# A change to a kernel

A Trainium2 kernel in raw Bass. Each change is traced through the code before it is run; then its result is given, and at the end why.

## The inputs

From the reference program:

~~~python
kernel_name = 'mk_macaron_d1_jaxref_r4_f051a0'
_drawn_inputs = setup_inputs
def setup_inputs(seed: int=0):
    np.random.seed(seed)
    _w = jnp.asarray
    def _L0_attn_setup():
        import jax, jax.numpy as jnp
        import numpy as np
        B, T, D = (2, 512, 512)
        QH, KVH = (16, 4)
        HD = D // QH
        def rotate_half(x):
            d = x.shape[-1] // 2
            return jnp.concatenate([-x[..., d:], x[..., :d]], axis=-1)
        def rope_tables(head_dim, seq_len, theta=10000.0):
            freqs = 1.0 / theta ** (jnp.arange(0, head_dim, 2, dtype=jnp.float32) / head_dim)
            t = jnp.arange(seq_len, dtype=jnp.float32)
            ang = t[:, None] * freqs[None, :]
            cos = jnp.tile(jnp.cos(ang), (1, 2))
            sin = jnp.tile(jnp.sin(ang), (1, 2))
            return (cos, sin)
        def apply_rope(x, cos, sin):
            c = cos[None, None, :, :]
            s = sin[None, None, :, :]
            return x * c + rotate_half(x) * s
        key = jax.random.key(seed)
        kx, kq, kk, kv, ko = jax.random.split(key, 5)
        scale = D ** (-0.5)
        return {'x': jax.random.normal(kx, (B, T, D), dtype=jnp.float32), 'wq': jax.random.normal(kq, (D, D), dtype=jnp.float32) * scale, 'wk': jax.random.normal(kk, (D, KVH * HD), dtype=jnp.float32) * scale, 'wv': jax.random.normal(kv, (D, KVH * HD), dtype=jnp.float32) * scale, 'wo': jax.random.normal(ko, (D, D), dtype=jnp.float32) * scale}
    _L0_attn_in = _L0_attn_setup()
    def _L0_ffn_setup():
        import jax, jax.numpy as jnp
        import numpy as np
        N_EXPERTS = 8
        TOP_K = 2
        D_MODEL = 512
        D_FF = 256
        BATCH, SEQ = (2, 512)
        def _trunc_normal(key, shape, fan_in):
            std = jnp.sqrt(1.0 / 3.0) / jnp.sqrt(float(fan_in))
            return jax.random.truncated_normal(key, -2.0, 2.0, shape, dtype=jnp.float32) * std
        key = jax.random.key(seed)
        kx, kr, k1, k2, k3 = jax.random.split(key, 5)
        x = jax.random.normal(kx, (BATCH, SEQ, D_MODEL), dtype=jnp.float32)
        router_w = jax.random.uniform(kr, (N_EXPERTS, D_MODEL), dtype=jnp.float32, minval=-1.0, maxval=1.0) / jnp.sqrt(float(D_MODEL))
        w1 = _trunc_normal(k1, (N_EXPERTS, D_MODEL, D_FF), D_MODEL)
        w2 = _trunc_normal(k2, (N_EXPERTS, D_MODEL, D_FF), D_MODEL)
        w3 = _trunc_normal(k3, (N_EXPERTS, D_FF, D_MODEL), D_FF)
        return {'x': x, 'router_w': router_w, 'w1': w1, 'w2': w2, 'w3': w3}
    _L0_ffn_in = _L0_ffn_setup()
    _d = {'L0_attn_x': _L0_attn_in['x'], 'L0_attn_wq': _L0_attn_in['wq'], 'L0_attn_wk': _L0_attn_in['wk'], 'L0_attn_wv': _L0_attn_in['wv'], 'L0_attn_wo': _L0_attn_in['wo'], 'L0_ffn_router_w': _L0_ffn_in['router_w'], 'L0_ffn_w1': _L0_ffn_in['w1'], 'L0_ffn_w2': _L0_ffn_in['w2'], 'L0_ffn_w3': _L0_ffn_in['w3']}
    _x0 = _d['L0_attn_x']
    _d['L0_attn_x'] = jax.random.normal(jax.random.fold_in(jax.random.key(seed), 1), (1, 2048, 512), dtype=_x0.dtype)
    del _x0
    return _d
def setup_inputs(seed=0):
    import zlib
    import numpy as np
    out = dict(_drawn_inputs(seed))
    spreads = {}
    factors = {}
    for name, (base, spread) in spreads.items():
        noise = np.random.default_rng([zlib.crc32(name.encode()), seed]).standard_normal(out[name].shape)
        drawn = base * np.exp(spread * noise) if base else spread * noise
        out[name] = jnp.asarray(drawn.astype(out[name].dtype))
    for name, factor in factors.items():
        out[name] = (out[name] * factor).astype(out[name].dtype)
    return out
~~~

## The kernel

This version passes the check below. Parts that the changes do not touch are left out, as marked.

~~~python
from contextlib import ExitStack
import concourse.bass as bass
from concourse import mybir
P = 128
T = 2048
D = 512
NT = T // P
NE = 8
FF = 256
NJ = 39
QH = 16
HD = 32
KVH = 4
NB = 4
BQ = 512
NG = 4
KT = 4 * NB
# ... lines 18 to 31 left out
C_TOK = C_IOTAJ + NJ * NE
# ... lines 33 to 65 left out
class Area:
    def __init__(self, nc, at, end):
        self.nc, self.at, self.end = nc, at, end
    def __call__(self, name, shape, dt=F32):
# ... lines 70 to 72 left out
        t = self.nc.alloc_sbuf_tensor_at(name, shape, dt, offset=self.at)
        self.at += -(-n // 32) * 32
        assert self.at <= self.end, (name, self.at, self.end)
        return t
class Ring:
# ... lines 78 to 80 left out
    def set_banks(self, ids, at=0):
        self.ids, self.n = ids, at
# ... lines 83 to 89 left out
def bk(g, i):
    return g.bank[i // 2][:, i % 2, :]
def router_memory(f, area, small, nx):
    R = Box()
    R.f, R.nx = f, nx
    R.XN = area(f"XN{f}", [P, 4 * nx, D])
    R.xT = area(f"xT{f}", [P, 4, D])
    R.st = small(f"st{f}", [P, 4, 6])
    R.mv = small(f"mv{f}", [P, 4, 2])
# ... lines 99 to 102 left out
def weight_memory(nc, f, at_hi, at_up, at_down):
    W = Box()
# ... lines 105 to 139 left out
    r.DW = small(f"DW{f}", [P, NJ])
    return r
def expert_memory(nc, f):
    x = Box()
    t = Area(nc, E_BIG, KEEP)
    x.XG = t(f"XG{f}", [P, NG, D])
    x.XH = t(f"XH{f}", [P, D], F32R)
    x.XL = t(f"XL{f}", [P, D], F32R)
    x.G1 = t(f"G1{f}", [P, FF])
    x.GG = t(f"GG{f}", [P, FF])
    x.GH = t(f"GH{f}", [P, FF], F32R)
    x.GL = t(f"GL{f}", [P, FF], F32R)
    x.DH = t(f"DH{f}", [P, 2, D], F32R)
    x.DL = t(f"DL{f}", [P, 2, D], F32R)
    x.Y = t(f"Y{f}", [P, 3, D])
    return x
def memory(nc, ctx, g):
    ctx.enter_context(nc.sbuf_tensor("fence", [P, (END - BASE) // 4 - 8], F32))
    keep = Area(nc, KEEP, END)
    g.Kc = keep("K", [P, C_PAD + 2])
    g.KB = keep("KB", [P, CBW], BF16)
    g.RT = keep("RT", [P, 4 * HD])
    g.PM = keep("PM", [P, 2, 16, 4])
    g.NM = keep("NM", [P, 16])
    g.M2 = keep("M2", [P, 4, 2, 4], F32R)
    g.mT = nc.alloc_sbuf_tensor_at("mT", [8, BQ], F32R, offset=keep.at)
    g.SM = keep("SM", [P, BQ])
    g.ones = keep("ones", [P, HD])
    g.ident = g.Kc[:, C_ID:C_ID + P]
    low = Area(nc, Q0, Q2)
    g.X = low("X0", [P, NT, D])
    g.R0 = router_memory(0, low, low, 2)
    g.W = [weight_memory(nc, 0, Q0, Q2, A_K), weight_memory(nc, 1, Q3, Q1, Q0)]
    g.r = [route_memory(nc, f) for f in range(2)]
    g.x = [expert_memory(nc, f) for f in range(2)]
    g.Qs = [nc.alloc_sbuf_tensor_at(f"Qs{b}", [P, QH, BQ], F32R, offset=Q0 + 32 * KB1 * b) for b in range(NB)]
    g.Ks = nc.alloc_sbuf_tensor_at("Ks", [P, KVH, T], F32R, offset=A_K)
    g.V = nc.alloc_sbuf_tensor_at("V", [P, NT, P], F32, offset=A_V)
# ... lines 178 to 191 stand in the diff
    p.WH = late("WQH", [P, 4, 768], F32R)
    p.WL = late("WQL", [P, 4, 768], F32R)
    p.XH = late("XHA", [P, 2, D], F32R)
    p.XL = late("XLA", [P, 2, D], F32R)
    a = g.a = Box()
    t = Area(nc, A_T, KEEP)
    a.P4 = [t(f"P4{i}", [P, 4, BQ]) for i in range(2)]
    ot0 = t("OT0", [P, 4, BQ])
    a.WO = t("WO", [P, 4, D])
    a.R = t("R", [P, 4, 4])
    low = Area(nc, Q0, Q1)
    a.XO = low("XO", [P, 4, D])
    a.OTs = [ot0, low("OT1", [P, 4, BQ])]
    g.R1 = router_memory(1, low, t, 1)
    big = Area(nc, Q1, Q2)
    a.P4 += [big(f"P4{i}", [P, 4, BQ]) for i in range(2, 4)]
    a.CH = [big(f"CH{i}", [P, 4, BQ]) for i in range(2)]
def dve_stats(g, R, x4, c):
    ins = g.nc.vector.bn_stats(R.st[:, c, :], x4[:, c, :])
    ins.then_inc(g.dv.sem, 1)
    g.dv.up()
def dve_solve(g, R, c0, c1, k):
    s, dve, dv, sm = g.s, g.nc.vector, g.dv, R.sm
    dve.wait_ge(dv.sem, dv.n)
    for c in range(c0, c1):
        dve.bn_aggr(R.mv[:, c, :], R.st[:, c, :]).then_inc(dv.sem, 1)
        dv.up()
    var, sd, y, t = (sm[:, j, c0:c1] for j in range(4))
    dve.wait_ge(dv.sem, dv.n)
    dve.tensor_scalar(var, R.mv[:, c0:c1, 1], 1e-5, None, ALU.add).then_inc(s(f"var{R.f}"), 1)
    dve.wait_ge(s(f"sd{R.f}"), k + 1)
    dve_newton(g, var, sd, y, t)
def dve_newton(g, var, sd, y, t):
    dve, dv = g.nc.vector, g.dv
    dve.reciprocal(y, sd).then_inc(dv.sem, 1)
    dve.wait_ge(dv.sem, dv.up())
    dve.tensor_tensor(t, y, y, ALU.mult).then_inc(dv.sem, 1)
    dve.wait_ge(dv.sem, dv.up())
    dve.tensor_tensor(t, t, var, ALU.mult).then_inc(dv.sem, 1)
    dve.wait_ge(dv.sem, dv.up())
    dve.tensor_scalar(t, t, -0.5, 1.5, ALU.mult, ALU.add).then_inc(dv.sem, 1)
# ... lines 233 to 239 left out
def dve_room(g, R, q):
    s, dve, old = g.s, g.nc.vector, q - R.nx
    if old >= 0:
        dve.wait_ge(s(f"xst{R.f}_{old % R.nx}"), 16 * (old // R.nx + 1))
        bank, use = g.ring.where[("turn", R.f, 4 * old + 3)]
        dve.wait_ge(s(f"full{bank}"), use + 1)
def dve_scale(g, R, q, x4, c):
    o = 4 * q % (4 * R.nx)
    g.nc.vector.tensor_scalar(R.XN[:, o + c, :], x4[:, c, :], R.mv[:, c, 0:1], R.sm[:, 2, c:c + 1],
                              ALU.subtract, ALU.mult).then_inc(g.s(f"xn{R.f}"), 1)
def sp_store_xn(g, R, q):
    s, sp = g.s, g.nc.sync
    o = 4 * q % (4 * R.nx)
    sp.wait_ge(s(f"xn{R.f}"), 4 * q + 4)
    sp.dma_start(g.xnd[R.f][512 * q:512 * q + 512, :].rearrange("(i p) d -> p i d", p=P),
                 R.XN[:, o:o + 4, :]).then_inc(s(f"xst{R.f}_{q % R.nx}"), 16)
# ... lines 256 to 260 left out
def pe_turn(g, R, i):
# ... lines 262 to 266 left out
    for k in range(4):
        ins = pe.transpose(bk(g, bank)[:, k * P:k * P + P], R.XN[:, i % (4 * R.nx), k * P:k * P + P], g.ident)
    ins.then_inc(s(f"full{bank}"), 1)
def act_turn(g, R, i):
# ... lines 271 to 276 left out
    act.copy(R.xT[:, i % 4, :], bk(g, bank)).then_inc(s(f"free{bank}"), 1)
def pe_logits(g, R, q):
# ... lines 279 to 282 left out
    for c0, c1, k in [(0, 3, k) for k in range(4)] + [(3, 4, k) for k in range(4)]:
# ... lines 284 to 287 left out
        for c in range(c0, c1):
            ins = pe.matmul(bk(g, bank)[32 * c:32 * c + 32, 0:P], g.RT[:, k * HD:k * HD + HD],
                            R.xT[:, c, k * P:k * P + P], start=(k == 0), stop=(k == 3))
    ins.then_inc(s(f"full{bank}"), 1)
def dve_logits(g, R, q):
# ... lines 293 to 295 left out
    dve.tensor_copy(R.xT[:, 0, 0:P], bk(g, bank)[:, 0:P]).then_inc(s(f"free{bank}"), 1)
def pe_best(g, R, q):
# ... lines 298 to 301 left out
    pe.transpose(bk(g, bank)[:, 0:P], R.xT[:, 0, 0:P], g.ident).then_inc(s(f"full{bank}"), 1)
# ... lines 303 to 311 left out
        ins = dve.max_index(R.I8[:, 4 * q + c, :], R.M8[:, 4 * q + c, :], bk(g, bank)[:, 32 * c:32 * c + NE])
# ... lines 313 to 319 left out
def sp_first(g):
    s, sp, d = g.s, g.nc.sync, g.d
    x = d["L0_attn_x"].rearrange("b t d -> (b t) d")
    for q in range(4):
        if q:
            sp.dma_start(g.X[:, 4 * q:4 * q + 4, :],
                         x[512 * q:512 * q + 512, :].rearrange("(i p) d -> p i d", p=P)).then_inc(s(f"x{q}"), 16)
        else:
            for i in range(4):
                sp.dma_start(g.X[:, i, :], x[P * i:P * i + P, :]).then_inc(s(f"x0_{i}"), 16)
# ... lines 330 to 337 left out
def pool_first(g):
# ... lines 339 to 342 left out
    for e in range(4):
        pool_low(g, 0, e)
# ... lines 345 to 361 left out
def dve_first(g):
    s, dve, R = g.s, g.nc.vector, g.R0
    for q in range(5):
        if q < 4:
            x4 = g.X[:, 4 * q:4 * q + 4, :]
            for c in range(4):
                if q == 0:
                    dve.wait_ge(s(f"x0_{c}"), 16)
                elif c == 0:
# ... lines 371 to 380 left out
def load_up(g, f, eng, lo, hi):
    for e in ORDER[f][lo:hi]:
        for h, w in enumerate((g.d["L0_ffn_w1"], g.d["L0_ffn_w2"])):
            eng.dma_start(
                g.W[f].WR[:, e * 2048:e * 2048 + 2048].rearrange("p (k h f) -> p k h f", k=4, h=2)[:, :, h, :],
                w[e].rearrange("(k p) f -> p k f", p=P)).then_inc(g.s(f"up{f}_{e}"), 16)
# ... lines 387 to 390 left out
def act_high(g, f, i):
    s, act, e = g.s, g.nc.scalar, ORDER[f][i]
    c = slice(e * 2048, e * 2048 + 2048)
    act.wait_ge(s(f"up{f}_{e}"), 32)
    act.copy(g.W[f].WH[:, c], g.W[f].WR[:, c]).then_inc(s(f"hi{f}"), 1)
# ... lines 396 to 399 left out
def pool_low(g, f, i):
    s, pool = g.s, g.nc.gpsimd
    pool.wait_ge(s(f"hi{f}"), i + 1)
    low_part(g, f, i, pool).then_inc(s(f"lop{f}"), 1)
def dve_low(g, f, i):
    s, dve = g.s, g.nc.vector
    dve.wait_ge(s(f"hi{f}"), i + 1)
    low_part(g, f, i, dve).then_inc(s(f"lov{f}"), 1)
def dve_route(g, f, R, low_in_between):
# ... lines 409 to 423 left out
    dve.tensor_tensor(r.A[:], r.OH[:, 0, :, :], r.OH[:, 1, :, :], ALU.add).then_inc(rt.sem, 1)
# ... lines 425 to 429 left out
    dve.tensor_reduce(r.tl[:], r.cm[:], AX.X, ALU.add).then_inc(rt.sem, 1)
# ... lines 431 to 434 left out
    dve.tensor_reduce(r.ba[:], r.c8[:], AX.X, ALU.add).then_inc(rt.sem, 1)
    dve.wait_ge(rt.sem, rt.up())
    dve.wait_ge(s(f"rank{f}"), 1)
    dve.scalar_tensor_tensor(
        out=r.SL[:], in0=r.ba[:].unsqueeze(1).to_broadcast([P, NT, NE]), scalar=128.0,
        in1=bk(g, 0)[:, 0:P].rearrange("p (i e) -> p i e", e=NE), op0=ALU.mult, op1=ALU.add).then_inc(rt.sem, 1)
# ... lines 441 to 445 left out
    dve.tensor_reduce(r.SF[:].rearrange("p (k i) -> p k i", k=2), r.OH[:], AX.X, ALU.add).then_inc(rt.sem, 1)
# ... lines 447 to 455 left out
    dve.tensor_scalar(r.wd[:, 2, :], r.wd[:, 1, :], 1.0, None, ALU.add).then_inc(rt.sem, 1)
# ... lines 457 to 465 left out
    def tok(h):
        at = C_TOK + (NT * h if f == 0 else 0)
        return K[:, at:at + NT]
# ... lines 469 to 484 left out
    dve.tensor_tensor(r.en[:], r.ba[:], r.tl[:], ALU.add).then_inc(rt.sem, 1)
# ... lines 486 to 489 left out
    dve.tensor_reduce(r.EF[:], r.cj[:], AX.X, ALU.add).then_inc(rt.sem, 1)
# ... lines 491 to 502 left out
    else:
        dve.tensor_scalar(r.TD[:], ps[:, 2 * NJ:3 * NJ], g.Kc[:, C_PAD + 1:C_PAD + 2], g.Kc[:, C_PAD:C_PAD + 1],
                          ALU.mult, ALU.add).then_inc(rt.sem, 1)
    dve.wait_ge(rt.sem, rt.up())
    if f == 0:
        dve.tensor_copy(r.TI[:], r.TF[:]).then_inc(rt.sem, 1)
        dve.wait_ge(rt.sem, rt.up())
        dve.tensor_scalar(r.TK[:], r.TI[:], T - 1, None, ALU.bitwise_and).then_inc(rt.sem, 1)
# ... lines 511 to 513 left out
    dve.tensor_tensor(r.DI[:], r.TD[:], r.TF[:], ALU.add).then_inc(rt.sem, 1)
# ... lines 515 to 520 left out
def pe_route(g, f):
    s, pe, r, at = g.s, g.nc.tensor, g.r[f], g.routed[f]
    one = g.KB[:, CB_ONE:CB_ONE + P]
    pe.wait_ge(s(f"route{f}"), at["A"])
    for i in range(NT):
        ins = pe.matmul(bk(g, 1)[:, 0:NE], one, r.A[:, i, :], start=(i == 0), stop=(i == NT - 1))
# ... lines 527 to 529 left out
        ins = pe.matmul(bk(g, 0)[:, (i + 1) * NE:P].rearrange("p (i e) -> p i e", e=NE), one,
                        r.A[:, i:i + 1, :].to_broadcast([P, NT - 1 - i, NE]), start=False, stop=(i == NT - 2))
    ins.then_inc(s(f"rank{f}"), 1)
    for q in range(4):
        pe.wait_ge(s(f"route{f}"), at["LL", q])
# ... lines 535 to 545 left out
def pool_experts(g, f, before_adding):
    s, pool, r, x = g.s, g.nc.gpsimd, g.r[f], g.x[f]
    b = f * NJ
    def gather(j):
        if j >= NG:
            pool.wait_ge(s("xgT"), b + j - NG + 1)
        pool.indirect_dma_start(
            out=x.XG[:, j % NG, :], out_offset=None, in_=g.xnd[f][:, :],
            in_offset=bass.IndirectOffsetOnAxis(ap=r.TK[:, j:j + 1], axis=0)).then_inc(s(f"xg{f}_{j % NG}"), 16)
    pool.wait_ge(s(f"route{f}"), g.routed[f]["DI"])
    nx = (g.R0, g.R1)[f].nx
    for n in range(nx):
        pool.wait_ge(s(f"xst{f}_{n}"), 16 * (4 // nx))
    for j in range(NG - 1):
        gather(j)
    for j in range(NJ + 1):
        if j + NG - 1 < NJ:
            gather(j + NG - 1)
        if j >= 1:
# ... lines 565 to 567 left out
            elif f == 1:
                pool.wait_ge(*added(g, 1, j - 2))
            rows = bass.IndirectOffsetOnAxis(ap=r.DI[:, j - 1:j], axis=0)
            y = x.Y[:, (j - 1) % 3, :]
            if f == 0:
                pool.indirect_dma_start(out=g.yd[:, :], out_offset=rows, in_=y, in_offset=None).then_inc(
                    added(g, 0, j - 1)[0], 16)
            else:
                pool.indirect_dma_start(out=g.out[:, :], out_offset=rows, in_=y, in_offset=None,
                                        compute_op=ALU.add).then_inc(s("add1"), 16)
def pe_experts(g, f):
    s, pe, r, x, W, ident = g.s, g.nc.tensor, g.r[f], g.x[f], g.W[f], g.ident
# ... lines 580 to 582 left out
    def transp(j):
        pe.wait_ge(s(f"xg{f}_{j % NG}"), 16 * (j // NG + 1))
# ... lines 585 to 588 left out
        for k in range(4):
            ins = pe.transpose(bk(g, 0)[:, k * P:k * P + P], x.XG[:, j % NG, k * P:k * P + P], ident)
        ins.then_inc(s("xgT"), 1)
    def up(j):
        if j == 0:
            pe.wait_ge(s(f"route{f}"), g.routed[f]["EI"])
            pe.wait_ge(s(f"hi{f}"), NE)
# ... lines 596 to 599 left out
        for n, (part, w) in enumerate(((x.XH, W.WH), (x.XH, W.WL), (x.XL, W.WH))):
# ... lines 601 to 610 left out
    def gtr(j):
# ... lines 612 to 614 left out
        for k in range(2):
            ins = pe.transpose(bk(g, 1)[:, k * P:k * P + P], x.GG[:, k * P:k * P + P], ident)
# ... lines 617 to 645 left out
def act_experts(g, f):
    s, act, r, x, W = g.s, g.nc.scalar, g.r[f], g.x[f], g.W[f]
    b = f * NJ
    def high(j):
# ... lines 650 to 652 left out
        act.copy(x.XH[:], bk(g, 0)).then_inc(s("xh"), 1)
# ... lines 654 to 658 left out
    def turned(j):
# ... lines 660 to 662 left out
        act.copy(x.GH[:] if j < NJ - 1 else x.G1[:], bk(g, 1)[:, 0:FF]).then_inc(s("gh"), 1)
    def split(j):
# ... lines 665 to 668 left out
        for k in range(2):
            act.copy(x.DH[:, k, :], W.W3[:, bass.ds(e * 1024 + k * 512, 512)]).then_inc(s("dh"), 1)
# ... lines 671 to 680 left out
def dve_experts(g, f):
    s, dve, r, x, W = g.s, g.nc.vector, g.r[f], g.x[f], g.W[f]
    b, bd = f * NJ, f * 2 * (NJ - 1)
    XHf, GHf, DHf = x.XH[:].bitcast(F32), x.GH[:].bitcast(F32), x.DH[:].bitcast(F32)
# ... lines 685 to 704 left out
    def weigh(j):
# ... lines 706 to 711 left out
    for j in range(NJ + 1):
# ... lines 713 to 720 left out
        if j >= 1:
            weigh(j - 1)
def sp_start_sums(g):
    s, sp, d = g.s, g.nc.sync, g.d
    sp.dma_start(g.out[T:T + P, :], d["consts"][:, C_ZERO:C_ZERO + D]).then_inc(s("dump"), 16)
def tops_of(G):
    return [("top", G, h, c, k) for h in range(4) for c in range(4) for k in range(G // 4 + 1)]
def pe_top(g, key):
    s, pe = g.s, g.nc.tensor
    _, G, h, c, k = key
    b = G // 4
    n = BQ if k < b else (c + 1) * P
    bank = pe_take(g, key)
    pe.matmul(bk(g, bank)[:, 0:n], g.Qs[b][0:96, G % 4 * 4 + h, c * P:c * P + P], g.Ks[0:96, G % 4, k * BQ:k * BQ + n],
              start=True, stop=True).then_inc(s(f"full{bank}"), 1)
def dve_top(g, key):
    s, dve = g.s, g.nc.vector
    _, G, h, c, k = key
    b = G // 4
    n = BQ if k < b else (c + 1) * P
# ... lines 741 to 743 left out
    if k < b:
        dve.tensor_reduce(dst, bk(g, bank)[:, 0:n], AX.X, ALU.max).then_inc(s(f"free{bank}"), 1)
    else:
        dve.tensor_tensor_reduce(
            out=bk(g, bank)[:, 0:n], in0=bk(g, bank)[:, 0:n], in1=g.KB[:, CB_MASK + BQ - n:CB_MASK + BQ], scale=1.0,
            scalar=-3.0e38, op0=ALU.add, op1=ALU.max, accum_out=dst).then_inc(s(f"free{bank}"), 1)
def dve_found(g, G):
# ... lines 751 to 754 left out
    dve.tensor_reduce(g.NM[:], g.PM[:, G % 2, :, 0:G // 4 + 1], AX.X, ALU.max, negate=True).then_inc(dv.sem, 1)
# ... lines 756 to 763 left out
def pe_found(g, G):
# ... lines 765 to 768 left out
    for c in range(4):
        ins = pe.transpose(bk(g, bank)[0:8, c * P:c * P + P], M2f[:, c, :, :].rearrange("p a h -> p (a h)"), g.ident)
    ins.then_inc(s(f"full{bank}"), 1)
def act_found(g, G):
# ... lines 773 to 776 left out
    act.copy(g.mT[:], bk(g, bank)[0:8, :]).then_inc(s(f"free{bank}"), 1)
def act_shared(g, key):
    at = g.shared.index(key)
    if at == 0:
        return
    kind, G = g.shared[at - 1]
    if kind == "found":
        g.nc.scalar.wait_ge(g.s("md"), 16 * G + 16)
    else:
        bank, use = g.ring.where[("tsum", G)]
        g.nc.scalar.wait_ge(g.s(f"full{bank}"), use + 1)
def sp_found(g, G):
    s, sp, md = g.s, g.nc.sync, g.md[G]
    bank, use = g.ring.where[("found", G)]
    h = G % 4 * 4
    sp.wait_ge(s(f"free{bank}"), use + 1)
    sp.dma_start(md, g.mT[:].bitcast(F32)).then_inc(s("md"), 16)
    sp.wait_ge(s("md"), 16 * G + 16)
    if G >= 4:
        sp.wait_ge(s(f"top{G % 4}"), 16 * (G // 4))
    sp.dma_start(g.Qs[G // 4][96:98, h:h + 4, :].bitcast(F32),
                 md.rearrange("(a h) n -> a h n", a=2)).then_inc(s(f"top{G % 4}"), 16)
def in_parts(i):
    return 1 <= i < 14
def project_plan(g):
    ring = g.ring
    ring.set_banks([5, 6, 7])
    ahead = [key for G in range(4) for key in tops_of(G)]
    g.fill = {i: [] for i in range(NT + 1)}
    g.found = {i: [] for i in range(NT + 1)}
    told = 0
    for i in range(NT + 1):
        if i < NT:
            total = 24 if in_parts(i) else 8
            for done in range(1, total + 1):
                if (total - done) % (total // 8) == 0 and done > total // 4 and i > 4 and ahead:
                    g.fill[i].append((done, ahead.pop(0)))
                    ring.take(g.fill[i][-1][1])
        else:
            for key in ahead:
                g.fill[i].append((0, key))
                ring.take(key)
            ahead = []
        if i >= 1:
            for q in range(5):
                ring.take(("stack", i - 1, q))
        if told < (64 - len(ahead)) // 16:
            g.found[i].append(told)
            ring.take(("found", told))
            told += 1
    assert told == 4
    g.shared = [("found", G) for G in range(4)]
# ... lines 829 to 842 stand in the diff
    def turns(i):
        if i >= 3:
            sp.wait_ge(s("rope"), i - 2)
        sp.dma_start(p.cs[:, i % 3, :], d["rope"][i * P:i * P + P, :]).then_inc(s(f"cs{i % 3}"), 16)
    rows(0)
# ... lines 848 to 891 stand in the diff
            for h in range(2):
# ... lines 893 to 906 stand in the diff
        dve.tensor_scalar(p.X[:, b, :], p.X[:, b, :], p.mv[:, b, 0:1], y, ALU.subtract, ALU.mult).then_inc(s("pxn"), 1)
    def low(i):
        dve.wait_ge(s("pxT"), i + 1)
        if in_parts(i - 2):
            dve.wait_ge(s("pP"), i - 1)
        dve.tensor_tensor(p.XL[:, i % 2, :], bk(g, 4), p.XH[:, i % 2, :].bitcast(F32), ALU.subtract).then_inc(s("pxl"), 1)
    def rope_split(i):
        b = i % 3
        flat = g.bank[i % 2][:].rearrange("p a n -> p (a n)")
        qk = hd(flat[:, 0:640])
        turn = lambda lo: p.cs[:, b, lo:lo + 16].unsqueeze(1).to_broadcast([P, 20, 16])
        dve.wait_ge(s("pP"), i + 1)
        dve.wait_ge(s(f"cs{b}"), 16 * (i // 3 + 1))
        if i:
            dve.wait_ge(s("pN"), i)
        dve.tensor_tensor(hd(p.t1[:]), qk, p.cs[:, b, 0:32].unsqueeze(1).to_broadcast([P, 20, HD]), ALU.mult)
        dve.tensor_tensor(hd(p.t2[:])[:, :, 0:16], qk[:, :, 16:32], turn(32), ALU.mult)
        dve.tensor_tensor(hd(p.t2[:])[:, :, 16:32], qk[:, :, 0:16], turn(48), ALU.mult).then_inc(s("rope"), 1)
        dve.wait_ge(s("rope"), i + 1)
        dve.tensor_tensor(p.t1[:], p.t1[:], p.t2[:], ALU.add).then_inc(s("rsum"), 1)
        if in_parts(i + 1):
            low(i + 1)
        r = hd(p.t1[:])
        if i + 2 < NT:
            scale(i + 2)
        dve.wait_ge(s("rsum"), i + 1)
        dve.wait_ge(s("ndup"), i + 1)
        if i:
            dve.wait_ge(*turned_from_n(g, i - 1))
        dve.tensor_tensor(p.N[:, 0:16, 64:96], r[:, 0:16, :], Nf[:, 0:16, 0:32], ALU.subtract)
        dve.tensor_tensor(p.N[:, 16:20, 32:64], r[:, 16:20, :], Nf[:, 16:20, 0:32], ALU.subtract).then_inc(s("pN"), 1)
    norm(0)
    scale(0)
    norm(1)
    scale(1)
    for i in range(NT + 1):
        for _, key in g.fill[i]:
            dve_top(g, key)
        for G in g.found[i]:
            dve_found(g, G)
        if i + 2 < NT:
            norm(i + 2)
        if i < NT:
            rope_split(i)
def act_project(g):
    s, act, p = g.s, g.nc.scalar, g.p
    hd = lambda ap: ap.rearrange("p (h d) -> p h d", d=HD)
    act.activation(g.NM[:, 0:1], g.Kc[:, C_ID:C_ID + 1], ACT.Sqrt)
    all_written(g, act.wait_ge)
    def root(i):
        act.wait_ge(s("pvar"), i + 1)
        act.activation(p.sm[:, 1:2], p.sm[:, 0:1], ACT.Sqrt).then_inc(s("psd"), 1)
    def turned(i):
# ... lines 960 to 966 stand in the diff
            act.wait_ge(s(f"full{bank}"), use + 1)
            src = bk(g, bank)[0:96, :].rearrange("p (h n) -> p h n", h=4)
            if q < 4:
                dst = g.Qs[i // 4][0:96, 4 * q:4 * q + 4, (i % 4) * P:(i % 4) * P + P]
            else:
                dst = g.Ks[0:96, :, i * P:i * P + P]
            act.copy(dst, src).then_inc(s(f"free{bank}"), 1)
    def doubled(i):
        flat = g.bank[i % 2][:].rearrange("p a n -> p (a n)")
        act.wait_ge(s("rope"), i + 1)
        act.copy(g.V[:, i, :], flat[:, 640:768]).then_inc(s("pv"), 1)
        r = hd(p.t1[:])
        act.wait_ge(s("rsum"), i + 1)
        if i:
            act.wait_ge(*turned_from_n(g, i - 1))
        act.copy(p.N[:, 0:16, 0:64].rearrange("p h (a d) -> p h a d", a=2),
                 r[:, 0:16, :].unsqueeze(2).to_broadcast([P, 16, 2, HD]))
        act.copy(p.N[:, 16:20, :].rearrange("p h (a d) -> p h a d", d=HD)[:, :, 0:3:2, :],
                 r[:, 16:20, :].unsqueeze(2).to_broadcast([P, 4, 2, HD])).then_inc(s("ndup"), 1)
    root(0)
    turned(0)
    root(1)
    act.wait_ge(s("wqkv"), 48)
    for o, n in ((0, 512), (512, 256)):
        act.copy(p.WH[:, :, o:o + n], p.WQ[:, :, o:o + n]).then_inc(s("wqh"), 1)
    for i in range(NT + 1):
        if i + 1 < NT:
            turned(i + 1)
        if i + 2 < NT:
            root(i + 2)
        if i >= 1:
            stack(i - 1)
        if i < NT:
            doubled(i)
        for G in g.found[i]:
            act_found(g, G)
        if i == NT - 1:
            act.wait_ge(s("pxn"), NT)
            act.activation(p.sm[:, 1:2], p.sm[:, 0:1], ACT.Exp)
def pe_project(g):
    s, pe, p, ident = g.s, g.nc.tensor, g.p, g.ident
    Nf = p.N[:].bitcast(F32)
    def transp(i):
        pe.wait_ge(s("pxn"), i + 1)
        if i:
            pe.wait_ge(s("pxT"), i)
# ... lines 1013 to 1019 stand in the diff
        if i == 0:
            pe.wait_ge(s("wqkv"), 48)
        if i >= 2:
            pe.wait_ge(s("rope"), i - 1)
            pe.wait_ge(s("pv"), i - 1)
# ... lines 1025 to 1031 stand in the diff
            if in_parts(i):
                if j == 0 and i == 1:
                    pe.wait_ge(s("wqh"), 2)
                elif j == 1 and i == 1:
                    pe.wait_ge(s("wql"), 2)
                elif j == 2:
                    pe.wait_ge(s("pxl"), i)
            for o, n in ((0, 512), (512, 256)):
                for k in range(4):
                    ins = pe.matmul(g.bank[i % 2][:, o // 512, 0:n], part[:, k * P:k * P + P], w[:, k, o:o + n],
                                    start=(j == 0 and k == 0), stop=(j == len(passes) - 1 and k == 3))
                    done += 1
                    if done == total:
                        ins.then_inc(s("pP"), 1)
                    if done in tops:
                        if i == 5 and done == min(tops):
                            for q in range(5):
                                b0, u0 = g.ring.where[("stack", 3, q)]
                                pe.wait_ge(s(f"free{b0}"), u0 + 1)
                        pe_top(g, tops[done])
    def stack(i):
        pe.wait_ge(s("pN"), i + 1)
        for q in range(5):
            bank = pe_take(g, ("stack", i, q))
            for h in range(4):
                ins = pe.transpose(bk(g, bank)[0:96, h * P:h * P + P], Nf[:, 4 * q + h, :], ident)
            ins.then_inc(s(f"full{bank}"), 1)
    transp(0)
    for i in range(NT + 1):
        if i < NT:
            qkv(i)
        if i == NT:
            for _, key in g.fill[NT]:
                pe_top(g, key)
        if i + 1 < NT:
            transp(i + 1)
        if i >= 1:
            stack(i - 1)
        for G in g.found[i]:
            pe_found(g, G)
def first(b, k):
    return max(0, k - 4 * b) * P
TILES = [(G, k) for G in range(4 * NB) for k in range(4 * (G // 4) + 4)]
LAST = {G: n for n, (G, k) in enumerate(TILES)}
MASKED = {n: i for i, n in enumerate(n for n, (G, k) in enumerate(TILES) if k >= G // 4 * 4)}
ADDED = ((), (), (0, 1, 3, 4, 6), (0, 1, 3, 4, 6, 7, 9))
LINKS = {n: i for i, n in enumerate(n for n, (G, k) in enumerate(TILES) if k in ADDED[G // 4][1:])}
SUMMED = {n: i for i, n in enumerate(n for n, (G, k) in enumerate(TILES) if k not in ADDED[G // 4])}
def buffer_of(n):
    return n % 2 if TILES[n][0] < 8 else n % 4
def held_before(n):
    return max((m for m in range(n) if buffer_of(m) == buffer_of(n)), default=None)
def link_with(n):
    G, k = TILES[n]
    at = ADDED[G // 4].index(k)
    return LINKS[n + ADDED[G // 4][1] - k] if at == 0 else LINKS[n]
def finish_plan(b):
    todo = [[("proj", b, c)] for c in range(4)]
    todo += [[("stats", b, c)] for c in range(4)]
    todo += [[("store", b), ("solve", b)]]
    todo += [[("scale", b, c)] for c in range(4)]
    todo += [[("turn", 4 * b + c)] for c in range(4)]
    return todo + [[("logits", b)], [("best", b)]]
def attend_plan(g):
    ring, plan = g.ring, []
    ahead = [key for G in range(4, 4 * NB) for key in tops_of(G)]
    later = {}
# ... lines 1099 to 1104 stand in the diff
            at = 4 * n + j
            plan.append(("score", n, j))
            weight += (BQ - first(b, k)) / BQ
            while ahead and given < 1.1 * weight:
                key = ahead.pop(0)
                given += 1 if key[4] < key[1] // 4 else (key[3] + 1) / 4
                plan.append(key)
                if not ahead or ahead[0][1] != key[1]:
                    plan.append(("solvemax", key[1]))
                    known.append((at + 4, key[1]))
                    told += 1
            due = later.pop(at, [])
            plan += due
            free = free or any(step[0] == "tsum" for step in due)
            if copying:
                plan.append(("foundcopy", copying.pop()))
            elif known and known[0][0] <= at and free and not (j >= 2 and n - 1 in LAST.values()):
                copying.append(known.pop(0)[1])
                plan.append(("found", copying[0]))
            if j == 1 and extra:
                plan += extra.pop(0)
            if j == 3 and n:
                plan.append(("weigh", n - 1))
                if n - 1 in LAST.values():
                    G0 = TILES[n - 1][0]
                    plan.append(("out", G0))
                    free = False
# ... lines 1132 to 1140 stand in the diff
        if (G, k) == (12, 1):
            plan.append(("up1", 0))
# ... lines 1143 to 1149 stand in the diff
        if c >= 2:
            plan.append(("turn", 12 + c - 2))
        if c < 4:
            plan.append(("split1", c))
    plan += [("logits", 3), ("best", 3), ("store", 3)]
    ring.set_banks([5, 6, 7], ring.n)
    for step in plan:
        if step[0] in ("top", "proj", "tsum", "even", "found"):
            ring.take(step)
        elif step[0] in ("turn", "logits", "best"):
            ring.take((step[0], 1, step[1]))
        if step[0] == "out":
            g.shared.append(("tsum", step[1]))
        elif step[0] == "foundcopy":
            g.shared.append(("found", step[1]))
    g.plan = plan
def all_projected(g, wait):
    wait(g.s("kone"), KVH)
    wait(g.s("ones"), 1)
    wait(g.s("pv"), NT)
    for bank in (5, 6, 7):
        wait(g.s(f"free{bank}"), g.projected[bank])
def pe_attend(g):
    s, pe, a, ident = g.s, g.nc.tensor, g.a, g.ident
    all_projected(g, pe.wait_ge)
    def score(n, j):
        G, k = TILES[n]
        o, i = first(G // 4, k), 4 * n + j
        if k == 0 and j == 0:
            pe.wait_ge(s(f"top{G % 4}"), 16 * (G // 4 + 1))
        if i >= 3:
            pe.wait_ge(s("exp"), i - 2)
        pe.matmul(bk(g, i % 3)[:, o:BQ], g.Ks[0:98, G % 4, k * P:k * P + P], g.Qs[G // 4][0:98, G % 4 * 4 + j, o:BQ],
                  start=True, stop=True).then_inc(s("score"), 1)
    def weigh(n):
        G, k = TILES[n]
        o, b, q, last = first(G // 4, k), G // 4, G % 4, n == LAST[G]
        pe.wait_ge(s("exp"), 4 * n + 4)
# ... lines 1188 to 1191 left out
        for h in range(4):
            ins = pe.matmul(bk(g, 3)[32 * h:32 * h + 32, o:BQ], g.V[:, k, q * HD:q * HD + HD],
                            a.P4[buffer_of(n)][:, h, o:BQ], start=(k == 0), stop=last)
        ins.then_inc(s("weigh"), 1)
# ... lines 1196 to 1200 left out
        if n in SUMMED:
# ... lines 1202 to 1204 left out
            for h in range(4):
                ins = pe.matmul(bk(g, 4)[32 * h:32 * h + 32, o:BQ], g.ones[:], a.P4[buffer_of(n)][:, h, o:BQ],
                                start=fresh, stop=last)
            ins.then_inc(s("sum"), 1)
    def tsum(key):
        bank = pe_take(g, key)
        pe.wait_ge(s("sm"), key[1] + 1)
        for c in range(4):
            ins = pe.transpose(bk(g, bank)[:, c * P:c * P + P], g.SM[:, c * P:c * P + P], ident)
        ins.then_inc(s(f"full{bank}"), 1)
    def even(key):
        b0, u0 = g.ring.where[("tsum", key[1])]
        pe.wait_ge(s(f"free{b0}"), u0 + 1)
        bank = pe_take(g, key)
        for c in range(4):
            for h in range(4):
                ins = pe.matmul(bk(g, bank)[32 * h:32 * h + 32, c * P:c * P + P],
                                a.R[:, c, h:h + 1].to_broadcast([P, HD]), ident, start=True, stop=True)
        ins.then_inc(s(f"full{bank}"), 1)
    def proj(key):
        _, b, c = key
# ... lines 1226 to 1228 left out
        b0, u0 = g.ring.where[("even", 4 * b + 3)]
        if c == 0:
            b1, u1 = g.ring.where[("even", 4 * b + 2)]
            pe.wait_ge(s(f"free{b1}"), u1 + 1)
        if b == 3:
            pe.wait_ge(s("exp"), 4 * len(TILES))
# ... lines 1235 to 1241 left out
    for step in g.plan:
# ... lines 1243 to 1245 left out
        elif kind == "weigh":
            weigh(step[1])
        elif kind == "top":
            pe_top(g, step)
        elif kind == "found":
            pe_found(g, step[1])
        elif kind == "tsum":
            tsum(step)
        elif kind == "even":
            even(step)
        elif kind == "proj":
            proj(step)
        elif kind == "turn":
            pe_turn(g, g.R1, step[1])
        elif kind == "logits":
            pe_logits(g, g.R1, step[1])
        elif kind == "best":
            pe_best(g, g.R1, step[1])
def act_attend(g):
# ... lines 1265 to 1267 left out
    def exp(n, j):
        G, k = TILES[n]
        o, i, old = first(G // 4, k), 4 * n + j, held_before(n)
        act.wait_ge(s("score"), i + 1)
        if j == 0 and old is not None:
            act.wait_ge(s("weigh"), old + 1)
# ... lines 1274 to 1277 left out
        act.activation(a.P4[buffer_of(n)][:, j, o:BQ], bk(g, i % 3)[:, o:BQ], ACT.Exp, scale=scale).then_inc(s("exp"), 1)
    def out(G):
        b = G // 4
        act.wait_ge(s("weigh"), LAST[G] + 1)
# ... lines 1282 to 1284 left out
        act.copy(a.OTs[b % 2][:, G % 4, :], bk(g, 3)).then_inc(s("oT"), 1)
        act.wait_ge(s("sum"), SUMMED[LAST[G]] + 1)
        act_shared(g, ("tsum", G))
        act.copy(g.SM[:], bk(g, 4)).then_inc(s("sm"), 1)
    for step in g.plan:
# ... lines 1290 to 1292 left out
        elif kind == "out":
            out(step[1])
        elif kind == "foundcopy":
            act_found(g, step[1])
        elif kind == "solve":
            act_sqrt(g, g.R1, 0, 4, step[1])
        elif kind == "norm1":
            act_sqrt(g, g.R1, step[1], step[1] + 1, 3 + step[1])
        elif kind == "turn":
            act_turn(g, g.R1, step[1])
        elif kind == "split1":
            act_high(g, 1, step[1])
def pool_attend(g):
    s, pool, a = g.s, g.nc.gpsimd, g.a
    all_projected(g, pool.wait_ge)
    def mask(n):
        G, k = TILES[n]
        o, p4 = first(G // 4, k), a.P4[buffer_of(n)]
        pool.wait_ge(s("exp"), 4 * n + 4)
        pool.affine_select(out=p4[:, :, o:o + P], in_=p4[:, :, o:o + P], pattern=[[0, 4], [1, P]],
                           compare_op=ALU.is_ge, fill=0.0, base=0, channel_multiplier=-1).then_inc(s("mask"), 1)
    def link(n):
        G, k = TILES[n]
        b = G // 4
        new = k == ADDED[b][1]
        to, one = a.CH[G % 2], a.P4[buffer_of(n)]
        two = a.P4[buffer_of(n - k + ADDED[b][0])] if new else to
        if new and G >= 10:
            pool.wait_ge(s("chain"), G - 9)
        if LINKS[n]:
            pool.wait_ge(s("link"), LINKS[n])
        for h in range(4):
            pool.wait_ge(s("exp"), 4 * n + h + 1)
            ins = pool.tensor_tensor(to[:, h, :], two[:, h, :], one[:, h, :], ALU.add)
        ins.then_inc(s("link"), 1)
    for step in g.plan:
        if step[0] == "score" and step[2] == 3:
            n = step[1]
            if n in MASKED:
# ... lines 1332 to 1346 stand in the diff
    def add(key):
        _, b, c = key
# ... lines 1349 to 1355 stand in the diff
        dve.wait_ge(s(f"free{bank}"), use + 1)
    def tsum(key):
        bank, use = g.ring.where[key]
        if key[1]:
            b0, u0 = g.ring.where[("even", key[1] - 1)]
            dve.wait_ge(s(f"full{b0}"), u0 + 1)
        dve.wait_ge(s(f"full{bank}"), use + 1)
        dve.reciprocal(a.R[:], bk(g, bank).rearrange("p (c j d) -> p c j d", c=4, j=4)[:, :, :, 0]).then_inc(
            s(f"free{bank}"), 1)
    def even(key):
        G = key[1]
        bank, use = g.ring.where[key]
        dve.wait_ge(s(f"full{bank}"), use + 1)
        dve.wait_ge(s("oT"), G + 1)
        o = a.OTs[G // 4 % 2][:, G % 4, :]
        if G < 15:
            dve.tensor_tensor(o, o, bk(g, bank), ALU.mult).then_inc(s(f"free{bank}"), 1)
            return
        for c in range(4):
            v = slice(c * P, c * P + P)
            ins = dve.tensor_tensor(o[:, v], o[:, v], bk(g, bank)[:, v], ALU.mult)
            ins.then_inc(s("norm") if c < 3 else s(f"free{bank}"), 1)
    for step in g.plan:
        kind = step[0]
        if kind == "top":
            dve_top(g, step)
        elif kind == "solvemax":
            dve_found(g, step[1])
        elif kind == "tsum":
            tsum(step)
        elif kind == "even":
            even(step)
        elif kind == "proj":
            add(step)
        elif kind == "stats":
            proj_added(step[1], step[2])
            dve_stats(g, g.R1, a.XO, step[2])
        elif kind == "solve":
            dve_solve(g, g.R1, 0, 4, step[1])
            dve_room(g, g.R1, step[1])
        elif kind == "scale":
            dve_scale(g, g.R1, step[1], a.XO, step[2])
        elif kind == "norm1":
            c = step[1]
            proj_added(3, c)
            dve_stats(g, g.R1, a.XO, c)
# ... lines 1402 to 1404 left out
            dve_scale(g, g.R1, 3, a.XO, c)
        elif kind == "logits":
            dve_logits(g, g.R1, step[1])
        elif kind == "best":
            dve_best(g, g.R1, step[1])
def sp_attend(g):
    s, sp, d, a = g.s, g.nc.sync, g.d, g.a
    all_projected(g, sp.wait_ge)
    sp.dma_start(a.WO[:], d["L0_attn_wo"].rearrange("(k p) n -> p k n", p=P)).then_inc(s("wo"), 16)
    def rows(t, b):
        return t[BQ * b:BQ * b + BQ, :].rearrange("(i p) d -> p i d", p=P)
    for step in g.plan:
# ... lines 1417 to 1419 left out
        elif kind == "xo":
# ... lines 1421 to 1424 left out
            sp.dma_start(a.XO[:], rows(d["L0_attn_x"].rearrange("b t d -> (b t) d"), b)).then_inc(s("xo"), 16)
        elif kind == "store":
            bank, use = g.ring.where[("proj", b, 3)]
            sp.wait_ge(s(f"free{bank}"), use + 1)
            sp.dma_start(rows(g.out, b), a.XO[:]).then_inc(s("stored"), 16)
        elif kind == "scale" and step[2] == 3:
            sp_store_xn(g, g.R1, b)
        elif kind == "norm1" and b == 3:
            sp_store_xn(g, g.R1, 3)
        elif kind == "up1":
            if b:
                sp.wait_ge(s("weigh"), len(TILES))
# ... lines 1437 to 1442 left out
    s, sp = g.s, g.nc.sync
# ... lines 1444 to 1447 left out
def build(nc, d, out):
    ctx = ExitStack()
    with ctx:
# ... lines 1451 to 1455 left out
        g.xnd = [nc.dram_tensor(f"xn_{f}", [T, D], F32, kind="Internal").ap() for f in range(2)]
        g.yd = nc.dram_tensor("y", [2 * T + 3 * P, D], F32, kind="Internal").ap()
        g.md = [nc.dram_tensor(f"top_{G}", [8, BQ], F32, kind="Internal").ap() for G in range(4 * NB)]
# ... lines 1459 to 1465 left out
        pe, act, dve, pool, sp = nc.tensor, nc.scalar, nc.vector, nc.gpsimd, nc.sync
# ... lines 1467 to 1508 left out
        for e in range(4, NE - 1):
            pool_low(g, 1, e)
# ... lines 1511 to 1519 left out
def consts():
# ... lines 1521 to 1523 left out
    k[:, C_PAD] = T + np.arange(P)
    k[:, C_PAD + 1] = -k[:, C_PAD]
    k[:, C_SPARE:C_SPARE + NJ] = -(2 * T + np.arange(P)[:, None] + P * (np.arange(NJ) % 3)[None, :])
# ... lines 1527 to 1540 left out
def rope_table():
    import numpy as np
    fr = np.float32(1.0) / np.float32(10000.0) ** (np.arange(0, HD, 2, dtype=np.float32) / np.float32(HD))
    ang = np.arange(T, dtype=np.float32)[:, None] * fr[None, :].astype(np.float32)
    c, s = np.cos(ang), np.sin(ang)
    return np.concatenate([c, c, -s, s], axis=1).astype(np.float32)
def router_rows(w):
    import numpy as np
    r = np.zeros((D, HD), np.float32)
    r[:, 0:NE] = np.asarray(w).T
    return r
def kernel(**inputs):
# ... lines 1553 to 1563 left out
    out = nc.dram_tensor("out", [T + P, D], mb.dt.float32, kind="ExternalOutput").ap()
    build(nc, aps, out)
    r = run_bass_kernel_spmd(nc, [arrays], core_ids=[0])
    return r.results[0]["out"][:T].reshape(1, T, D)
~~~

## The check

Each version is built for the chip and then run in the instruction-level simulator with its race detector on. The run must end, and the outputs must be finite and agree with the reference within bounds. A version can fail by a data race, a semaphore race, a deadlock, NaN or inf, wrong values, a read of memory that it has not written, or a refusal by the build. The simulator fills memory that was never written with NaN and refuses most reads of bytes that still belong to an earlier tile.

## Change 1, to the kernel above

~~~diff
--- before.py
+++ after.py
@@ -178,14 +178,14 @@
     p = g.p = Box()
     t = Area(nc, A_T, KEEP)
     p.WQ = t("WQ", [P, 4, 768])
-    p.X = t("XA", [P, 3, D])
+    p.X = t("XA", [P, 4, D])
     p.cs = t("cs", [P, 3, 64])
-    p.xT = t("xTA", [P, D])
+    p.xT = {0: g.SM[:], 14: p.X[:, 1, :], 15: p.X[:, 2, :]}
     p.t1 = t("t1", [P, 640])
     p.t2 = t("t2", [P, 640])
     p.N = t("NA", [P, 20, 96], F32R)
     p.st = t("stA", [P, 6])
-    p.mv = t("mvA", [P, 3, 2])
+    p.mv = t("mvA", [P, 4, 2])
     p.sm = t("smA", [P, 4])
     p.ST = Area(nc, Q2, Q3)("ST", [P, 6, D])
     late = Area(nc, Q3, A_K)
@@ -829,14 +829,16 @@
 def turned_from_n(g, i):
     bank, use = g.ring.where[("stack", i, 4)]
     return g.s(f"full{bank}"), use + 1
+def halves_on(g, i, n):
+    return g.s(f"on{i % 4}"), 32 * (i // 4 - (i % 4 < 3)) + 16 * n
 def sp_project(g):
     s, sp, d, p = g.s, g.nc.sync, g.d, g.p
     all_written(g, sp.wait_ge)
     x = d["L0_attn_x"].rearrange("b t d -> (b t) d")
     def rows(i):
-        if i >= 3:
-            sp.wait_ge(s("paT"), i - 2)
-        sp.dma_start(p.X[:, i % 3, :], x[i * P:i * P + P, :]).then_inc(s(f"xa{i % 3}"), 16)
+        if i >= 4:
+            sp.wait_ge(s("paT"), i - 3)
+        sp.dma_start(p.X[:, i % 4, :], x[i * P:i * P + P, :]).then_inc(s(f"xa{i % 4}"), 16)
         if i < 3:
             for h in range(2):
                 sp.dma_start(p.ST[:, 2 * i + h, :], g.yd[T * h + i * P:T * h + i * P + P, :]).then_inc(s(f"st{i}"), 16)
@@ -848,44 +850,40 @@
     for name, o, n in (("wq", 0, 512), ("wk", 512, 128), ("wv", 640, 128)):
         sp.dma_start(p.WQ[:, :, o:o + n], d[f"L0_attn_{name}"].rearrange("(k p) n -> p k n", p=P)).then_inc(s("wqkv"), 16)
     turns(0)
+    for i in range(1, 4):
+        rows(i)
     for i in range(1, NT + 4):
+        if 4 <= i < NT:
+            rows(i)
         if i < NT:
-            rows(i)
             turns(i)
         for G in g.found.get(i - 3, ()):
             sp_found(g, G)
 def pool_project(g):
     s, pool, p = g.s, g.nc.gpsimd, g.p
     all_written(g, pool.wait_ge)
-    def both(lo, hi, name):
-        pool.dma_start(g.yd[lo:hi, :], g.yd[T + lo:T + hi, :], accum_op=ALU.add,
-                       max_dma_last_dim=8192).then_inc(s(name), 16)
-    both(3 * P, BQ, "both0")
-    for b in range(1, NB):
-        both(BQ * b, BQ * b + BQ, f"both{b}")
     pool.memset(g.ones[:], 1.0).then_inc(s("ones"), 1)
     for j, (o, n) in enumerate(((0, 512), (512, 256))):
         pool.wait_ge(s("wqh"), j + 1)
         pool.tensor_tensor(p.WL[:, :, o:o + n], p.WQ[:, :, o:o + n], p.WH[:, :, o:o + n].bitcast(F32),
                            ALU.subtract).then_inc(s("wql"), 1)
     for i in range(3, NT):
-        pool.wait_ge(s(f"xa{i % 3}"), 16 * (i // 3 + 1))
-        if i % 4 == 0 or i == 3:
-            pool.wait_ge(s(f"both{i // 4}"), 16)
-        pool.dma_start(p.X[:, i % 3, :], g.yd[i * P:i * P + P, :], accum_op=ALU.add).then_inc(s(f"xb{i % 3}"), 16)
+        b = i % 4
+        pool.wait_ge(s(f"xa{b}"), 16 * (i // 4 + 1))
+        for h in range(2):
+            if h:
+                pool.wait_ge(*halves_on(g, i, 1))
+            pool.dma_start(p.X[:, b, :], g.yd[T * h + i * P:T * h + i * P + P, :], accum_op=ALU.add).then_inc(
+                halves_on(g, i, h + 1)[0], 16)
         if 6 <= i < 6 + KVH:
             pool.memset(g.Ks[96:98, i - 6, :].bitcast(F32), 1.0).then_inc(s("kone"), 1)
-        if i == 5:
-            for j in range(3):
-                pool.wait_ge(s(f"st{j}"), 32)
-            both(0, 3 * P, "bothlast")
 def dve_project(g):
     s, dve, dv, p = g.s, g.nc.vector, g.dv, g.p
     Nf = p.N[:].bitcast(F32)
     hd = lambda ap: ap.rearrange("p (h d) -> p h d", d=HD)
     all_written(g, dve.wait_ge)
     def norm(i):
-        b = i % 3
+        b = i % 4
         if i < 3:
             dve.wait_ge(s(f"xa{b}"), 16)
             dve.wait_ge(s(f"st{i}"), 32)
@@ -893,14 +891,14 @@
                 dve.tensor_tensor(p.X[:, b, :], p.X[:, b, :], p.ST[:, 2 * i + h, :], ALU.add).then_inc(dv.sem, 1)
                 dve.wait_ge(dv.sem, dv.up())
         else:
-            dve.wait_ge(s(f"xb{b}"), 16 * (i // 3))
+            dve.wait_ge(*halves_on(g, i, 2))
         dve.bn_stats(p.st[:], p.X[:, b, :]).then_inc(dv.sem, 1)
         dve.wait_ge(dv.sem, dv.up())
         dve.bn_aggr(p.mv[:, b, :], p.st[:]).then_inc(dv.sem, 1)
         dve.wait_ge(dv.sem, dv.up())
         dve.tensor_scalar(p.sm[:, 0:1], p.mv[:, b, 1:2], 1e-5, None, ALU.add).then_inc(s("pvar"), 1)
     def scale(i):
-        b = i % 3
+        b = i % 4
         v, sd, y, u = (p.sm[:, j:j + 1] for j in range(4))
         dve.wait_ge(s("psd"), i + 1)
         dve_newton(g, v, sd, y, u)
@@ -960,7 +958,7 @@
         act.wait_ge(s("paT"), i + 1)
         if i:
             act.wait_ge(s("pP"), i)
-        act.copy(p.XH[:, i % 2, :] if in_parts(i) else p.xT[:], bk(g, 4)).then_inc(s("pxT"), 1)
+        act.copy(p.XH[:, i % 2, :] if in_parts(i) else p.xT[i], bk(g, 4)).then_inc(s("pxT"), 1)
     def stack(i):
         for q in range(5):
             bank, use = g.ring.where[("stack", i, q)]
@@ -1013,7 +1011,7 @@
             if in_parts(i - 1):
                 pe.wait_ge(s("pxl"), i - 1)
         for k in range(4):
-            ins = pe.transpose(bk(g, 4)[:, k * P:k * P + P], p.X[:, i % 3, k * P:k * P + P], ident)
+            ins = pe.transpose(bk(g, 4)[:, k * P:k * P + P], p.X[:, i % 4, k * P:k * P + P], ident)
         ins.then_inc(s("paT"), 1)
     def qkv(i):
         pe.wait_ge(s("pxT"), i + 1)
@@ -1025,7 +1023,7 @@
         if in_parts(i):
             passes = ((p.XH[:, i % 2, :], p.WH), (p.XH[:, i % 2, :], p.WL), (p.XL[:, i % 2, :], p.WH))
         else:
-            passes = ((p.xT[:], p.WQ),)
+            passes = ((p.xT[i], p.WQ),)
         tops = dict(g.fill[i])
         total, done = 8 * len(passes), 0
         for j, (part, w) in enumerate(passes):
@@ -1099,6 +1097,10 @@
     told, weight, given, extra, known, copying, free = 4, 0.0, 0.0, [], [], [], True
     def put(at, step):
         later.setdefault(at, []).append(step)
+    def residual(at, b):
+        put(at, ("xo", b))
+        put(at + 10, ("xoy", b, 0))
+        put(at + 22, ("xoy", b, 1))
     for n, (G, k) in enumerate(TILES):
         b = G // 4
         for j in range(4):
@@ -1132,9 +1134,11 @@
                     put(at + 4, ("tsum", G0))
                     put(at + 8, ("even", G0))
                     if G0 % 4 == 3:
-                        put(at + 2, ("xo", G0 // 4))
-                        put(at + 7, ("xob", G0 // 4))
-                        put(at + 9, ("finish", G0 // 4))
+                        if b == 1:
+                            residual(at + 2, 0)
+                        until = at + (34 if b == 1 else 9)
+                        put(until, ("finish", G0 // 4))
+                        residual(until + 62, G0 // 4 + 1)
             for step in [p for p in plan[-8:] if p[0] == "finish"]:
                 plan.remove(step)
                 extra += finish_plan(step[1])
@@ -1143,7 +1147,7 @@
         if k == 0:
             assert told > G, (told, G)
     assert not later and not extra and not ahead, (later, extra, len(ahead))
-    plan += [("weigh", len(TILES) - 1), ("out", 15), ("xo", 3), ("xob", 3), ("up1", 4), ("tsum", 15), ("even", 15)]
+    plan += [("weigh", len(TILES) - 1), ("out", 15), ("up1", 4), ("tsum", 15), ("even", 15)]
     for c in range(6):
         if c < 4:
             plan += [("proj", 3, c), ("norm1", c)]
@@ -1332,15 +1336,14 @@
                 mask(n)
             if n in LINKS:
                 link(n)
-        elif step[0] == "xob":
-            b = step[1]
-            pool.wait_ge(s("xo"), 16 * b + 16)
-            if b == 0:
-                pool.wait_ge(s("bothlast"), 16)
-            pool.dma_start(a.XO[:], g.yd[BQ * b:BQ * b + BQ, :].rearrange("(i p) d -> p i d", p=P),
-                           accum_op=ALU.add).then_inc(s("xob"), 16)
-        elif step[0] == "split1":
-            pool_low(g, 1, step[1])
+        elif step[0] == "xoy":
+            _, b, h = step
+            if h:
+                pool.wait_ge(s("xoy"), 32 * b + 16)
+            else:
+                pool.wait_ge(s("xo"), 16 * b + 16)
+            pool.dma_start(a.XO[:], g.yd[T * h + BQ * b:T * h + BQ * b + BQ, :].rearrange("(i p) d -> p i d", p=P),
+                           accum_op=ALU.add).then_inc(s("xoy"), 16)
 def dve_attend(g):
     s, dve, a = g.s, g.nc.vector, g.a
     all_projected(g, dve.wait_ge)
@@ -1349,7 +1352,7 @@
         bank, use = g.ring.where[key]
         dve.wait_ge(s(f"full{bank}"), use + 1)
         if c == 0:
-            dve.wait_ge(s("xob"), 16 * b + 16)
+            dve.wait_ge(s("xoy"), 32 * b + 32)
         dve.tensor_tensor(a.XO[:, c, :], bk(g, bank), a.XO[:, c, :], ALU.add).then_inc(s(f"free{bank}"), 1)
     def proj_added(b, c):
         bank, use = g.ring.where[("proj", b, c)]
~~~

### Trace

1. Hunks in order.
   - Memory: `p.X` goes from 3 to 4 slots, `p.mv` to 4, and `p.xT` becomes a dict over `g.SM`, X slot 1 and X slot 2.
   - `halves_on` is added, with semaphores `on0`..`on3`. `rows` uses `i % 4`.
   - `sp_project`: rows 1 to 3 are issued early.
   - `pool_project`: the `both` DMAs in `yd` are removed, and each row gets two accumulating DMAs.
   - `norm`, `scale`, `turned`, `transp` and `qkv` are re-indexed.
   - `attend_plan`: `residual` places `xo` and two `xoy` steps; `finish` moves for b == 1; the final `xo`/`xob` are dropped.
   - `pool_attend`: `xob` is replaced by `xoy`, and the branch `elif step[0] == "split1": pool_low(g, 1, step[1])` is removed.
   - `dve_attend`: `add` waits for `xoy` at `32 * b + 32`.

2. Space. XA grows from 3·2048 = 6144 to 8192 bytes and the 2048-byte xTA goes, so the net is 0. `mvA` goes from 24 to 32 bytes, and both occupy one 32-byte unit. N and all later tensors keep their offsets; cs moves but ends where xTA ended.

3. `xT`. Does a new location clash?
   - Index 0 uses `g.SM`, [128, 512] fp32, which matches the 2048 bytes needed. The other printed writers of its bytes are `act_found`, through `mT` at the same offset, in project trips after 4, and `out` in attend, which follows scores PE issues after `qkv`; `turned(1)` has waited for `pP` 1 before either.
   - Index 14 writes X slot 1, last held by row 13. `turned(14)` waits for `paT` 15, so transpose 13 has read it.
   - Index 15 writes slot 2, held by row 14; `paT` 16 covers transpose 14.
   - No row beyond 15 reloads either slot. The only other indices outside `in_parts` are 0, 14 and 15, so the dict has every key. All are fp32, as WQ is.

4. Slots and counts in project.
   - `rows(4)` waits for `paT` 1, so row 0 in slot 0 has been transposed. `rows(15)` waits for 12, so row 11 is done.
   - `xa0` reaches 16, 32, 48, 64 for rows 0, 4, 8, 12, matching `16 * (i // 4 + 1)`.
   - `halves_on` gives row 3 on3 16/32; row 4 on0 16/32 (4//4 − 1 = 0); row 8 on0 48/64; row 15 on3 112/128. Each semaphore counts two DMAs per use.
   - The second accumulate waits for the first, which the Trainium skill requires, since an accumulating DMA reads its destination and writes it later. The load before it is covered by the `xa` wait.
   - `norm` waits for both halves. Rows 0 to 2 still add both halves from ST.

5. Can SP or Pool block project? SP's trip 4 follows `turns(3)`, which needs `rope` 1, and `rows(4)` needs `paT` 1. DVE needs row 4 at `norm(4)` in trip 2, after `rope_split(1)`, when `rope` is 2. At a middle trip, `rows(8)` follows `turns(7)` with `rope` 5, and `norm(8)` runs after `rope` reaches 6. No cycle appears.

6. Removed `both` DMAs: who read the folded `yd`? The old row adds and `xob` did. Both now read rows at offset 0 and offset T, so each residual gets both experts' results once. No writer of `yd` remains in these phases, so the removed `both0` and `bothlast` waits are not needed.

7. Residual schedule.
   - For G0 = 3: `xo` at +2, `xoy` at +12 and +24, `finish` at +34, `xo` for block 1 at +96.
   - `finish_plan` has 4+4+1+4+4+2 = 19 groups, taken one per tile, that is one per 4 steps. The last `scale` is group 13, about 52 steps in, so `xo` 62 steps later follows the last XO reader and `store` in plan order. All 19 take 76 steps, ending near +110, before G = 4..7 (32 tiles, 128 steps) end.
   - For G0 = 11, block 3's last step is at +93 of 256, so `later` empties.
   - `xoy` counts 32 per block: the first waits for `xo` `16 * b + 16`, the second for `32 * b + 16`, the add for `32 * b + 32`. The SP waits before an `xo` load are left out and unchanged. The order above satisfies their likely reading.

8. Removed Pool branch. Before, `split1` steps with c = 0..3 ran `act_high(g, 1, c)` on ACT and `pool_low(g, 1, c)` on Pool. The plan still emits `plan.append(("split1", c))`, and ACT still raises `hi1`. Does another line now do the low parts of index 0..3 for f = 1?
   - `pool_first` has `for e in range(4): pool_low(g, 0, e)`, which is f = 0.
   - The loop in `build` is `for e in range(4, NE - 1): pool_low(g, 1, e)`, so indices 4, 5, 6 only.
   - `build` is untouched, and in the old program its loop started at 4 exactly because attend had done 0 to 3.
   So four low parts and four `lop1` increments are lost. `lop1` now ends at 3, where the passing version ended at 7.

9. Consequence. `up` in `pe_experts` multiplies `(x.XH, W.WL)` for whichever expert a tile holds. For f = 1, WL of four experts is now unwritten under that name. PE's lines after `pe.wait_ge(s(f"hi{f}"), NE)` are left out, so the `lop1` threshold is not visible. PE must wait for Pool's low parts before reading WL, and the passing run would have raced without a wait covering all seven. Such a wait cannot be met with 3: the first `up` of the second expert pass stops, its `DVE` and ACT partners follow, and the kernel never ends. `hi1` still reaches NE, so PE gets as far as that wait. If no wait covered them, the same matmul would read bytes WL never wrote.

10. Weighing. Slots, counts and the residual schedule hold in the printed lines. The missing `pool_low` is certain on every schedule. The Pool count falls four short at the first `up` of f = 1, before any bad WL byte can be used, so a hang is forecast. An unwritten read is the less likely alternative, depending on the unseen threshold.

Verdict before the run: it deadlocks (chance of passing: 4 in 100).

### Result

The version deadlocked.

~~~text
DeadlockException: Deadlock detected!
simulate(): machine quiescent with 9 timeline(s) still parked — deadlock:
  Core 0: PE is stuck at I-18104 (EventSemaphore, just before kernel.py:607): lop1 (Sem241) is 3 and must be >= 7. Everything found on this core that adds to it has run; PL I-17694 (TensorTensor, kernel.py:399) is the last in program order.
  Core 0: PL is stuck at I-17726 (EventSemaphore, just before kernel.py:576): y (Sem155) is 39 and must be >= 40. DVE I-22290 (TensorScalarPtr, kernel.py:709) would add 1, but comes 13 instructions after I-22254, where DVE is stuck; 38 more instructions would add to it.
  Core 0: SP is stuck at I-23585 (EventSemaphore, just after kernel.py:389): add1 (Sem247) is 0 and must be >= 624. PL I-17729 (DMACopy, kernel.py:576) would add 16, but comes 2 instructions after I-17726, where PL is stuck; 38 more instructions would add to it.
  Core 0: ACT is stuck at I-21029 (Activation, kernel.py:658): h (Sem161) is 39 and must be >= 40. PE I-18120 (Matmult, kernel.py:607) would add 1, but comes 12 instructions after I-18104, where PE is stuck; 38 more instructions would add to it.
  Core 0: DVE is stuck at I-22254 (TensorTensor, kernel.py:692): g1 (Sem168) is 39 and must be >= 40. ACT I-21029 (Activation, kernel.py:658) would add 1, but ACT is stuck at it; 38 more instructions would add to it.
~~~

## Trying a fix

Steps 8 and 9 found this fault: the removed `split1` branch of `pool_attend` held the `pool_low` calls for indices 0 to 3 of f = 1, so PE finds `lop1` at 3 where it needs 7. Pool, SP, ACT and DVE only wait behind PE. The branch has to return in `pool_attend`.

~~~diff
--- before.py
+++ after.py
@@ -1345,4 +1345,6 @@
             pool.dma_start(a.XO[:], g.yd[T * h + BQ * b:T * h + BQ * b + BQ, :].rearrange("(i p) d -> p i d", p=P),
                            accum_op=ALU.add).then_inc(s("xoy"), 16)
+        elif step[0] == "split1":
+            pool_low(g, 1, step[1])
 def dve_attend(g):
     s, dve, a = g.s, g.nc.vector, g.a
~~~

Four `pool_low` calls add 4 to the 3 of the loop in `build`, so `lop1` reaches 7 and WL is written for indices 0 to 3. Each waits for `hi1`, which ACT raises at the same `split1` step, as in the passing version. The run already got through attention and the first expert pass with the new residual schedule. The remaining risk is a wrong value or a late race that the deadlock hid. Chance of passing: 90 in 100.

The patched version passed the check.

The run confirms that the two restored lines end the deadlock and that, with them, the new slots, counts and residual schedule pass the check; the patched version was not run on a chip. The patch cures the fault: Pool again does the low parts of indices 0 to 3 for f = 1. It adds no wait beyond the passing version's own and gives up no part of the change. The try says that the branch has to return in `pool_attend`; that is too strict. Starting the loop in `build` at 0 would also bring `lop1` to 7, with the four calls made later. That form was not run, and the left-out lines around the loop and in `weight_memory` would have to be read first.

## Why change 1 failed

A greater-or-equal wait is met only if enough increments remain in the program; no order of events can make up for deleted ones. The rule comes from the code, and the Trainium skill's page on debugging hangs lists unsatisfiable semaphore waits as a cause, so a chip would hang too. Before the change, the `split1` branch and the loop in `build` together covered indices 0 to 6.

The trace in hindsight. The forecast was right. Step 8 decided it, by matching the deleted branch with `range(4, NE - 1)`, and it holds. Recounted: 6144 + 2048 = 8192 bytes; row 15 gives 112/128 on `on3`; `finish_plan` has 19 groups; the last `scale` falls near +86, before `xo` at +96; block 3's last `xoy` is at +93 of 256.

Step 9 inferred the wait and its threshold of seven, since those lines are left out; the message confirms both and places the stop at the first tile of the second pass. Step 7 left the SP waits before `xo` open. The patched version keeps the X slots, `xT` aliases, `on` counts and residual schedule, and the check accepts them.

To carry over. When a change deletes a block of an engine's step loop, list every call in it, including branches beside the one being rewritten, and recount each semaphore those calls raise against the remaining callers' index ranges.
